# A change to a kernel

A Trainium2 kernel in raw Bass. Each change is traced through the code before it is run; then its result is given, and at the end why.

## The inputs

From the reference program:

~~~python
kernel_name = 'mk_adaln_attn_ffn_d1_seqx_r8_0d0b8c'
~~~

The reference program's inputs, by name, type and shape:

~~~text
x: float32 [64, 32, 512]
itok_B_0_15: int32 [64]
condB_codebook: float32 [64]
L0_cond_weights: float32 [16, 32, 32]
L0_attn_Wq: float32 [512, 4096]
L0_attn_bq: float32 [4096]
L0_attn_Wk: float32 [512, 4096]
L0_attn_bk: float32 [4096]
L0_attn_Wv: float32 [512, 4096]
L0_attn_bv: float32 [4096]
L0_attn_Wo: float32 [4096, 512]
L0_attn_bo: float32 [512]
L0_attn_gq: float32 [4096]
L0_attn_gk: float32 [4096]
L0_cond2_weight: float32 [512, 512]
L0_cond2_scale_log: float32 [512, 4, 1]
L0_cond2_lora_A: float32 [64, 512]
L0_cond2_lora_B: float32 [512, 64]
L0_ffn_A: float32 [8, 16, 512]
L0_ffn_B: float32 [8, 512, 16]
L0_ffn_Wr: float32 [8, 512]
L0_ffn_br: float32 [8]
~~~

## The kernel

This version passes the check below. Parts that the changes do not touch are left out, as marked.

~~~python
from contextlib import ExitStack
import concourse.bass as bass
from concourse import mybir
F32 = mybir.dt.float32
F32R = mybir.dt.float32r
I32 = mybir.dt.int32
ALU = mybir.AluOpType
ACT = mybir.ActivationFunctionType
AX = mybir.AxisListType.X
P = 128
B, C, D = 64, 32, 512
KI = D // P
TOK = B * C
HALF = TOK // 2
NT = TOK // P
NB = P // C
NCH = 4
TC = NT // NCH
CH = TC * P
# ... lines 20 to 30 left out
E_ = 8
R_ = 16
LR = E_ * R_ + E_
OUT_SCALE = E_ * (32.0 / R_)
# ... lines 35 to 43 left out
STEPS = NCH * NP
# ... lines 45 to 58 left out
def build(nc, x_nat, x_tr, cond_w, cond_idx, codebook, wqk, wv_in, wo_in, vecs, bo, w2, scale_log,
# ... lines 60 to 62 left out
    with ExitStack() as ctx:
        def sb(name, shape, dt=F32):
            return ctx.enter_context(nc.sbuf_tensor(name, shape, dt))
        def sem(name):
            return ctx.enter_context(nc.semaphore(name))
# ... lines 68 to 71 left out
        br_sb = sb("br_sb", [P, E_])
# ... lines 73 to 107 left out
        with ExitStack() as mem_b:
            small = mem_b.enter_context(nc.sbuf_tensor("small", [P, 1536], F32))
            b_part_hi = mem_b.enter_context(nc.sbuf_tensor("b_part_hi", [P, D], F32R))
            weights_b = mem_b.enter_context(nc.sbuf_tensor("weights_b", [P, 2624], F32))
# ... lines 112 to 124 left out
        x_in = {c: t[:, k * 2048:(k + 1) * 2048].rearrange("p (t f) -> p t f", t=TC)
# ... lines 126 to 136 left out
        update = (qreg[:, 1024:2048], accr[:, 2048:3072])
# ... lines 138 to 147 left out
        pt = weights_b[:, 0:2048].rearrange("p (a h t n) -> p a h t n", a=2, h=2, t=TC)
        vb_first = qreg[:, 3072:4096].rearrange("p (t n) -> p t n", t=TC)
        vb = [values_b[:, k:k + 2, :].rearrange("p a n -> p (a n)").rearrange("p (t n) -> p t n", t=TC) for k in (2, 0)]
        wo_raw = (accr[:, 3072:4096], accr[:, 2048:3072])
        xr = [accr[:, k:k + 2048].rearrange("p (i n) -> p i n", i=KI) for k in (0, 2048)]
        awr_sb = small[:, 0:KI * LR].rearrange("p (i n) -> p i n", i=KI)
        b_sb = small[:, 0:D]
        lowmat = small[:, KI * LR:2 * KI * LR].rearrange("p (i n) -> p i n", i=KI)
# ... lines 156 to 158 left out
        lex = small[:, 1124:1156].rearrange("p (t e) -> p t e", t=TC)
        rl = weights_b[:, 2048:2048 + TC * LR].rearrange("p (t n) -> p t n", t=TC)
# ... lines 161 to 164 left out
        bank = [ctx.enter_context(nc.psum_tensor(f"bank{i}", [P, 512], F32)) for i in range(8)]
        def bank_a(s):
            return bank[4 - 4 * (s % 2)]
        def bank_b(s):
            return bank[5 - 4 * (s % 2)]
        def bank_c(s):
            return bank[6 - 4 * (s % 2)]
        def values(b):
            return vb_first if b in (1, 3) else vb[b % 2]
        def pv_bank(b, r):
            return bank[4 + 2 * (b % 2) + r]
        def pv_part(b, r, h):
            return pv_bank(b, r)[:, h * 256:(h + 1) * 256].rearrange("p (t n) -> p t n", t=TC)
        def ot_part(o, r):
            return o.rearrange("p (t r n) -> p r t n", t=TC, r=2)[:, r]
        def mix_bank(g, r):
            return bank[4 * (g == 1) + r]
        def mix_block(q, j):
            src = bank[0][q * C:(q + 1) * C, :].rearrange("p (m t j) -> p j t m", m=C // NB, j=NB)[:, j]
            return mixw[j * C:(j + 1) * C, :, j * C + q:(j + 1) * C:NB], src
        ld_cond = sem("ld_cond")
        ld_x = [sem(f"ld_x{c}") for c in range(NCH)]
# ... lines 187 to 196 left out
        ld_res = [sem("ld_res0"), sem("ld_res1")]
        iota_done = sem("iota_done")
        warm_ready = sem("warm_ready")
        const_done = sem("const_done")
        mix_zero = sem("mix_zero")
        mix_raw = sem("mix_raw")
        mix_done = sem("mix_done")
        onehot_done = sem("onehot_done")
        vec_ready = sem("vec_ready")
        chain = sem("chain")
        mixed = sem("mixed")
        x_act = sem("x_act")
        x_dve = sem("x_dve")
        t_hi = sem("t_hi")
        t_lo = sem("t_lo")
        p_done = {j: sem(f"p{j}_done") for j in range(1, 8)}
        a1_kept = sem("a1_kept")
        a2_kept = sem("a2_kept")
        a3_kept = sem("a3_kept")
        c11_done = sem("c11_done")
        c12_done = sem("c12_done")
        c21_done = sem("c21_done")
        c22_done = sem("c22_done")
        gq_lo = sem("gq_lo")
        gq_hi = sem("gq_hi")
        sq_ready = sem("sq_ready")
        acc_done = sem("acc_done")
        scored = sem("scored")
        kept = sem("kept")
        spilled = sem("spilled")
        w_hi = {g: sem(f"w{g}_hi") for g in (1, 6, 7, 3, 4)}
        w_lo = {g: sem(f"w{g}_lo") for g in (1, 6, 7, 3, 4)}
        s_added = {g: sem(f"s{g}_added") for g in (1, 2, 3, 4)}
        v_hi = {j: sem(f"v{j}_hi") for j in range(1, 8)}
        v_lo = {j: sem(f"v{j}_lo") for j in range(1, 8)}
        sv_added = {g: sem(f"sv{g}_added") for g in (1, 2, 3, 4)}
        v_stored = {c: sem(f"v_stored{c}") for c in (11, 12, 21, 22)}
        lora_done = sem("lora_done")
        lora_used = sem("lora_used")
        w_eff_done = sem("w_eff_done")
        stat_done = sem("stat_done")
        var_ready = sem("var_ready")
        std_ready = sem("std_ready")
        rqk_ready = sem("rqk_ready")
        pt_zero = sem("pt_zero")
        sm_scaled = sem("sm_scaled")
        sm_shift = sem("sm_shift")
        sm_exp = sem("sm_exp")
        sm_rinv = sem("sm_rinv")
        p_ready = sem("p_ready")
        pt_ready = sem("pt_ready")
        pv_done = sem("pv_done")
        o_hi = sem("o_hi")
        o_lo = sem("o_lo")
        wo_hi = sem("wo_hi")
        wo_lo = sem("wo_lo")
        o_done = sem("o_done")
        o_sum = sem("o_sum")
        res_done = sem("res_done")
        low_raw = sem("low_raw")
# ... lines 257 to 262 stand in the diff
        lowt_raw = sem("lowt_raw")
        lowt_done = sem("lowt_done")
        lowt_lo = sem("lowt_lo")
        b_hi = sem("b_hi")
        b_lo = sem("b_lo")
        fin_raw = sem("fin_raw")
        fin_done = sem("fin_done")
        stored = sem("stored")
        def sq_q_lo(s):
            return 4 * s + 1
        def sq_k_hi(s):
            return 4 * s + 2
        def sq_k_lo(s):
            return 4 * s + 3
        def sq_q_hi(s):
            return 4 * s + 4
        SQ_DIRECT = 8
        N_SQ = 4 * N_QK
        def sq_slot(count):
            return sqst[:, (count - 1 - SQ_DIRECT) % 3, :]
        def acc_of(kind, n):
            return acc[:, kind, n * CH:(n + 1) * CH]
        def quad(s):
            return (s - N_QK) // 4
        block = ctx.enter_context(nc.Block())
        @block.sync
        def _(sp):
            def load_x(c):
                sp.dma_start(x_in[c], x_nat[:, c * TC:(c + 1) * TC, :]).then_inc(ld_x[c], 16)
            sp.dma_start(cw, cond_w).then_inc(ld_cond, 16)
            load_x(0)
            load_x(2)
            sp.dma_start(wraw[:, 0:1024], wqk[0]).then_inc(ld_raw, 16)
            load_x(1)
            load_x(3)
            sp.dma_start(br_sb[:, :], br).then_inc(ld_ffn, 16)
            sp.dma_start(bo_sb[:, :], bo).then_inc(ld_ffn, 16)
            def load_raw(h):
                sp.wait_ge(w_lo[1], h)
                sp.wait_ge(w_lo[4], h)
                sp.wait_ge(s_added[3], h)
                sp.wait_ge(s_added[4], h)
                sp.dma_start(wraw[:, 0:1024], wqk[h]).then_inc(ld_raw, 16)
            load_raw(1)
            sp.wait_ge(mixed, 4 * KI)
            sp.wait_ge(t_lo, 16)
            sp.dma_start(qv[0], w2[:, 0:1024]).then_inc(ld_quant[0], 16)
            sp.dma_start(la[0], lora_a).then_inc(ld_quant[0], 16)
            sp.dma_start(lbt[0], lora_bt).then_inc(ld_quant[0], 16)
            def load_v_raw(g, half):
                if g == 0 and half == 0:
                    sp.wait_ge(w_lo[1], H)
                    sp.wait_ge(w_lo[4], H)
                    sp.wait_ge(s_added[3], H)
                    sp.wait_ge(s_added[4], H)
                elif g == 0:
                    for k in (6, 7, 3):
                        sp.wait_ge(w_lo[k], H)
                elif half == 0:
                    sp.wait_ge(v_lo[1], g)
# ... lines 323 to 327 left out
                sp.dma_start(wraw[:, half * 1024:(half + 1) * 1024], wv_in[g][:, half * 1024:(half + 1) * 1024])\
                  .then_inc(ld_vraw[half], 16)
# ... lines 330 to 347 left out
            def load_scores(q):
# ... lines 349 to 351 left out
                sp.dma_start(sc[q % 2].rearrange("p (a n) -> p a n", a=8),
                             spill[8 * g:8 * g + 8, :, c * TC * C:(c + 1) * TC * C].rearrange("a p n -> p a n"))\
                  .then_inc(ld_sc[q % 2], 16)
            def load_v(b):
# ... lines 356 to 358 left out
                sp.dma_start(values(b), v_spill[p, c * TC:(c + 1) * TC].rearrange("t p n -> p t n"))\
# ... lines 360 to 422 left out
            for b in range(2, STEPS, 2):
# ... lines 424 to 444 left out
                if c >= 1 and p == 14 and c + 1 < NCH:
                    load_res(c + 1)
            for i in range(KI):
                store_out(NCH - 1, i)
            sp.wait_ge(stored, 16 * NCH * KI)
        @block.tensor
        def _(pe):
            def warm_up(count):
                for _ in range(count):
                    pe.matmul(bank[7][:, 0:P], rqk[:, 0:P], rqk[:, 0:P], start=True, stop=True)
# ... lines 455 to 458 left out
            for m in range(C // NB):
                for q in range(NB):
                    ins = pe.matmul(bank[0][q * C:(q + 1) * C, m * B:(m + 1) * B], cw[:, (NB * m + q) * C:(NB * m + q + 1) * C],
                                    onehot, start=True, stop=True)
            ins.then_inc(mix_raw, 1)
            for i in range(8):
                q = i % NB
                pe.matmul(bank[7][q * C:(q + 1) * C, 0:B], cw[:, i * C:(i + 1) * C], onehot, start=True, stop=True)
            warm_up(7)
            def mix(g):
                n, kt = g // 2, g % 2
                for r, (c, i) in enumerate(((n, kt), (n + 2, kt), (n + 2, kt + 2), (n, kt + 2))):
# ... lines 471 to 474 left out
                    for t in range(TC):
                        ins = pe.matmul(mix_bank(g, r)[:, t * P:(t + 1) * P], x_in[c][:, t, i * P:(i + 1) * P],
                                        mixw[:, c * TC + t, :], start=True, stop=True)
                    ins.then_inc(mixed, 1)
            def lora(ob):
                pe.matmul(bank[7 if ob % 2 else 3][:, :], lbt[ob // 2][:, ob * P:(ob + 1) * P], la[ob // 2],
# ... lines 481 to 569 left out
            def scores(h):
                dst = bank[3 + 4 * (h % 2)]
# ... lines 572 to 579 left out
                for n in range(NCH):
                    s, part = 2 * h + n % 2, ("lo", "hi")[n // 2]
                    q, k = blk["q_" + part, s % (3 if part == "lo" else 2)], blk["k_" + part, s % 2]
                    for t in range(TC):
                        for j in range(NB):
                            cols = slice(t * P + j * C, t * P + (j + 1) * C)
                            at = (n * TC + t) * C
# ... lines 587 to 589 left out
            def norm_sums():
                pe.wait_ge(acc_done, N_SQ - SQ_DIRECT)
                pe.wait_ge(kept, H)
                for t in range(NT):
                    for j in range(NB):
                        cols = slice(t * P + j * C, t * P + (j + 1) * C)
                        pe.matmul(bank[3][j * C:(j + 1) * C, t:t + 1], acc[:, 0, cols], ones[:, 0:1], start=True, stop=True)
                for j in range(NB):
                    keys = acc[:, 1, :].rearrange("p (t n) -> p t n", t=NT)[:, :, j * C:(j + 1) * C]
                    ins = pe.matmul(bank[7][j * C:(j + 1) * C, :].rearrange("p (t k) -> p t k", t=NT), ones[:, 0:C], keys,
# ... lines 600 to 629 left out
            def pv(b):
# ... lines 631 to 643 left out
                if c >= 1 and p == 4:
                    pe.wait_ge(rl_kept, 2 * c)
# ... lines 646 to 649 left out
                for h in range(2):
                    for t in range(TC):
                        for d in range(2):
                            for r in range(2):
                                rows = slice(r * 64, (r + 1) * 64)
                                out = pv_bank(b, r)[d * 64:(d + 1) * 64, (h * TC + t) * 64:(h * TC + t + 1) * 64]
# ... lines 656 to 682 left out
            def project_out(b, outputs=range(KI)):
# ... lines 684 to 687 left out
                for i in outputs:
# ... lines 689 to 693 left out
                    for h in range(2):
                        col = h * D + i * P
                        for wpart, opart in ((0, 0), (0, 1), (1, 0)):
                            ins = pe.matmul(bank[i][:, :], wo_slot(p)[:, wpart, col:col + P], ot[:, b % 2, opart, h, :],
# ... lines 698 to 703 left out
            def low_product(half):
                pe.wait_ge(w_eff_done, 2)
                pe.wait_ge(ld_awr, 16)
                for i in (2 * half, 2 * half + 1):
                    for ob in range(KI):
                        at = (ob % 2) * D + i * P
                        ins = pe.matmul(bank[4 + half][:, (i % 2) * LR:(i % 2 + 1) * LR], qf[ob // 2][:, at:at + P],
                                        awr_sb[:, ob, :], start=(ob == 0), stop=(ob == KI - 1))
                ins.then_inc(low_raw, 1)
            def job_bank(c, k):
                return bank[(7, 4, 5, 6, 7, 4, 5)[k] if c == NCH - 1 else (4, 5, 4, 4, 5, 4, 5)[k]]
            def low_rank(c, half):
                pe.wait_ge(res_done, KI * (c + 1))
                pe.wait_ge(low_ready, 2)
                for t in (2 * half, 2 * half + 1):
                    for i in range(KI):
                        ins = pe.matmul(job_bank(c, half)[:, (t % 2) * LR:(t % 2 + 1) * LR],
                                        xr[c % 2][:, i, t * P:(t + 1) * P], lowmat[:, i, :],
                                        start=(i == 0), stop=(i == KI - 1))
                ins.then_inc(rl_done, 1)
            def low_rank_last():
                c = NCH - 1
                pe.wait_ge(fin_done, KI * c)
                for i in range(KI):
                    pe.wait_ge(res_done, KI * c + i + 1)
                    for t in range(TC):
                        ins = pe.matmul(job_bank(c, t // 2)[:, (t % 2) * LR:(t % 2 + 1) * LR],
                                        xr[c % 2][:, i, t * P:(t + 1) * P], lowmat[:, i, :],
                                        start=(i == 0 and t % 2 == 0), stop=(i == KI - 1), skip_group_check=True)
                        if i == KI - 1 and t % 2 == 1:
                            ins.then_inc(rl_done, 1)
            def transpose_low(c):
                pe.wait_ge(low_scaled, c + 1)
                for t in range(TC):
                    ins = pe.transpose(job_bank(c, 2)[:, t * P:(t + 1) * P], rl[:, t, 0:E_ * R_], ident[:, :])
                ins.then_inc(lowt_raw, 1)
            def expert(c, i, parts=((0, 0), (1, 0), (0, 1))):
                for bp, lp in parts:
                    if i == 0 and (bp, lp) == (0, 0):
                        pe.wait_ge(b_lo, 1)
                        pe.wait_ge(lowt_done, c + 1)
                    if i == 0 and lp == 1:
                        pe.wait_ge(lowt_lo, c + 1)
                    ins = pe.matmul(job_bank(c, 3 + i)[:, :], b_part[bp][:, i * P:(i + 1) * P], low_t[lp],
                                    start=((bp, lp) == (0, 0)), stop=(lp == 1), skip_group_check=True)
                if parts[-1] == (0, 1):
                    ins.then_inc(fin_raw, 1)
            project_out(0, (3, 2, 0, 1))
            for b in range(2, STEPS, 2):
                c, p = b // NP, b % NP
                pv(b)
                pv(b + 1)
                project_out(b - 1)
                pe.wait_ge(o_lo, 2 * b + 2)
                if b == 4:
                    low_product(0)
                    low_product(1)
                if c >= 1:
                    if p == 2:
                        low_rank(c - 1, 0)
                        low_rank(c - 1, 1)
                    if p == 6:
                        transpose_low(c - 1)
                    if p in (8, 10):
                        expert(c - 1, p - 8)
                        expert(c - 1, p - 7)
                project_out(b)
            def hold(count):
                for _ in range(count):
# ... lines 773 to 779 stand in the diff
                expert(NCH - 1, i, ((0, 0), (1, 0)))
            for i in range(2):
                expert(NCH - 1, i, ((0, 1),))
            for i in range(2, KI):
                expert(NCH - 1, i)
        @block.scalar
        def _(act):
            act.dma_start(idx_i[:, :], cond_idx).then_inc(ld_cond, 16)
            act.dma_start(cb[:, :], codebook).then_inc(ld_code, 16)
            act.dma_start(sl[:, :], scale_log).then_inc(ld_code, 16)
            act.dma_start(vec[:, :, :], vecs).then_inc(ld_vec, 16)
            act.wait_ge(const_done, 1)
            act.activation(qn[:, 0:1], ones[:, 0:1], ACT.Copy)
            def split_qk(g, h):
                col, n, src = {1: (0, 512, 0), 6: (1024, 512, 1024), 7: (2048, 256, 1536), 3: (2560, 256, 1792),
                               4: (3072 + 512 * (h % 2), 256, 768)}[g]
                if g in (1, 4):
                    act.wait_ge(ld_raw, 16 * (h + 1))
                else:
                    act.wait_ge(s_added[{6: 2, 7: 3, 3: 4}[g]], h + 1)
                if g == 4:
                    if h >= 2:
                        act.wait_ge(p_done[4], 2 * h - 2)
                elif h >= 1:
                    act.wait_ge(p_done[{1: 2, 6: 5, 7: 7, 3: 3}[g]], 2 * h)
                act.activation(wa[:, col:col + n], wraw[:, src:src + n], ACT.Copy).then_inc(w_hi[g], 1)
            def split_v(j, q):
                if j in (1, 2):
                    act.wait_ge(ld_vraw[0], 16 * (q + 1))
                elif j == 4:
                    act.wait_ge(ld_vraw[1], 16 * (q + 1))
                else:
                    act.wait_ge(sv_added[{6: 2, 5: 1, 7: 3, 3: 4}[j]], q + 1)
                if q >= 1:
                    act.wait_ge(p_done[j], N_QK + 4 * q)
                elif j == 1:
                    act.wait_ge(p_done[2], N_QK)
                elif j == 2:
                    act.wait_ge(p_done[4], N_QK - 2)
                elif j == 5:
                    act.wait_ge(p_done[5], N_QK)
                elif j == 6:
                    act.wait_ge(scored, H - 1)
                elif j == 7:
                    act.wait_ge(p_done[3], N_QK)
                else:
                    act.wait_ge(scored, H)
                act.activation(wv[:, WV[j]:WV[j] + 512], v_raw[j], ACT.Copy).then_inc(v_hi[j], 1)
            act.wait_ge(mix_zero, 1)
            act.wait_ge(mix_raw, 1)
            for q in (2, 3):
                for j in range(NB):
                    dst, src = mix_block(q, j)
                    act.activation(dst, src, ACT.Copy).then_inc(mix_done, 1)
            def x_blocks(g):
                n, kt = g // 2, g % 2
                cols = slice(n * CH, (n + 1) * CH)
                act.wait_ge(mixed, 4 * g + 1)
                act.activation(xs_hi[:, 0, kt, cols], mix_bank(g, 0)[:, :], ACT.Copy).then_inc(x_act, 1)
                act.wait_ge(mixed, 4 * g + 2)
                if g >= 2:
                    act.wait_ge(x_dve, 7 * (g - 2) + 4)
                act.activation(b12[g], mix_bank(g, 1)[:, :], ACT.Copy).then_inc(x_act, 1)
                act.wait_ge(mixed, 4 * g + 3)
                act.activation(xs_hi[:, 2, kt, cols], mix_bank(g, 2)[:, :], ACT.Copy).then_inc(x_act, 1)
                act.wait_ge(mixed, 4 * g + 4)
                act.activation(xs_hi[:, 1, kt, cols], mix_bank(g, 3)[:, :], ACT.Copy).then_inc(x_act, 1)
            def x_differences(g):
                n, kt = g // 2, g % 2
                cols = slice(n * CH, (n + 1) * CH)
                for j, slot, made in ((1, 5, 2), (3, 7, 4), (2, 6, 5), (4, 4, 7)):
                    act.wait_ge(x_dve, 7 * g + made)
                    act.activation(xs_hi[:, slot - 1, kt, cols], tt[g % 2][j], ACT.Copy).then_inc(t_hi, 1)
            def keep_a1(s):
# ... lines 854 to 858 left out
                else:
                    act.activation(a1, bank_a(s)[:, :], ACT.Copy).then_inc(a1_kept, 1)
            def keep_a2(s):
# ... lines 862 to 866 left out
                else:
                    act.activation(a2[s % 2], bank_a(s)[:, :], ACT.Copy).then_inc(a2_kept, 1)
            def keep_a3(s):
# ... lines 870 to 874 left out
                else:
                    act.activation(a3, bank_a(s)[:, :], ACT.Copy).then_inc(a3_kept, 1)
            def square(count, kind, n, src, bias):
# ... lines 878 to 883 left out
                if bias is None:
                    act.activation(dst, src, ACT.Square).then_inc(sq_ready, 1)
                else:
                    act.activation(dst, src, ACT.Square, bias=bias, scale=1.0).then_inc(sq_ready, 1)
            def gain(name, s, ready):
                q = blk[name, s % (3 if name == "q_lo" else 2)]
                act.activation(q, q, ACT.Copy, scale=vec[:, s // 2, 3:4]).then_inc(ready, 1)
# ... lines 891 to 953 left out
            def split_o(p):
# ... lines 955 to 964 left out
                act.activation(wo_slot(p)[:, 0, :], wo_raw[p % 2], ACT.Copy).then_inc(wo_hi, 1)
# ... lines 966 to 979 left out
            for s in range(N_QK, N_ST):
# ... lines 981 to 999 left out
                if r == 2 and q + 1 < QUADS:
                    split_v(2, q + 1)
                if s == N_ST - 1:
                    for b in range(2):
                        out_hi(b, 0)
                        out_hi(b, 1)
                act.wait_ge(p_done[4], s + 1)
                if s == N_QK:
                    act.wait_ge(acc_done, N_SQ - SQ_DIRECT)
                else:
                    act.wait_ge(v_stored[21], 16 * (s - N_QK))
                act.activation(v_out[21], bank_a(s)[:, :], ACT.Copy).then_inc(c21_done, 1)
                if r == 3 and q + 1 < QUADS:
                    split_v(4, q + 1)
                if s == N_ST - 4:
                    for j in (6, 5, 7, 3):
                        act.wait_ge(v_lo[j], QUADS)
                    act.activation(weights_b[:, 0:2048], ones[:, 0:1].broadcast_to([P, 2048]), ACT.Copy, scale=0.0)\
                       .then_inc(pt_zero, 1)
                if s == N_ST - 2:
                    split_o(0)
                if s == N_QK + 1:
                    act.wait_ge(var_ready, 1)
                    act.activation(qn[:, :], qv1n[:, :], ACT.Sqrt).then_inc(std_ready, 1)
                    act.wait_ge(var_ready, 2)
                    act.activation(kn, kv, ACT.Sqrt).then_inc(std_ready, 1)
            def low_keep(half):
                act.wait_ge(low_raw, half + 1)
                act.activation(lowmat[:, 2 * half:2 * half + 2, :], bank[4 + half][:, 0:2 * LR].rearrange("p (i n) -> p i n", i=2),
                               ACT.Copy).then_inc(low_ready, 1)
            def expert_exp(c):
                act.wait_ge(logit_shift, c + 1)
                act.activation(lex, lex, ACT.Exp).then_inc(logit_exp, 1)
            def keep_lowt(c):
                act.wait_ge(lowt_raw, c + 1)
                if c >= 1:
                    act.wait_ge(fin_raw, KI * c)
                act.activation(low_t[0], bank[5 if c == NCH - 1 else 4][:, :], ACT.Copy).then_inc(lowt_done, 1)
            split_o(1)
            exponent(1)
            split_o(2)
            for b in range(2, STEPS, 2):
                c, p = b // NP, b % NP
                out_hi(b, 0)
                out_hi(b, 1)
                if b + 1 < NP:
                    split_o(b + 1)
                out_hi(b + 1, 0)
                out_hi(b + 1, 1)
                if b == 4:
                    low_keep(0)
                    low_keep(1)
                if b == 12:
                    act.wait_ge(ld_ffn, 48)
                    act.activation(b_part[0], b_sb, ACT.Copy).then_inc(b_hi, 1)
                if b + 2 < NP:
                    split_o(b + 2)
                if c >= 1 and p == 2:
                    expert_exp(c - 1)
                if c >= 1 and p == 6:
# ... lines 1060 to 1065 stand in the diff
        def _(pool):
            pool.memset(rqk[:, 0:P], 1.0).then_inc(warm_ready, 1)
            pool.iota(row_i[:, :], pattern=[[0, 1]], base=0, channel_multiplier=1).then_inc(iota_done, 1)
            pool.memset(ones[:, :], 1.0).then_inc(const_done, 1)
            pool.memset(mixw, 0.0).then_inc(mix_zero, 1)
            pool.memset(ident[:, :], 0.0).then_inc(const_done, 1)
            pool.wait_ge(const_done, 2)
            pool.affine_select(out=ident[:, :], in_=ident[:, :], compare_op=ALU.not_equal, fill=1.0,
                               base=0, pattern=[[-1, P]], channel_multiplier=1).then_inc(const_done, 1)
            def add_qk(k, h):
                a11, a12, a21, a22 = (wraw[:, i * 256:(i + 1) * 256] for i in range(4))
                s2, s1, s3, s4 = (wraw[:, 1024 + i * 256:1280 + i * 256] for i in range(4))
                if k == 1:
                    pool.wait_ge(ld_raw, 16 * (h + 1))
                    if h >= 1:
                        pool.wait_ge(w_lo[6], h)
                    pool.tensor_tensor(s1, a21, a22, ALU.add).then_inc(s_added[1], 1)
                if k == 2:
                    pool.wait_ge(s_added[1], h + 1)
                    pool.tensor_tensor(s2, s1, a11, ALU.subtract).then_inc(s_added[2], 1)
                if k == 3:
                    if h >= 1:
                        pool.wait_ge(w_lo[7], h)
                    pool.tensor_tensor(s3, a11, a21, ALU.subtract).then_inc(s_added[3], 1)
                if k == 4:
                    pool.wait_ge(s_added[2], h + 1)
                    if h >= 1:
                        pool.wait_ge(w_lo[3], h)
                    pool.tensor_tensor(s4, a12, s2, ALU.subtract).then_inc(s_added[4], 1)
            def add_v(q, parts=(1, 2)):
                a11, a12, a21, a22 = (wraw[:, i * 512:(i + 1) * 512] for i in range(4))
                s2, s1, s3, s4 = (s_v[:, i * 512:(i + 1) * 512] for i in range(4))
                if 1 in parts:
                    pool.wait_ge(ld_vraw[0], 16 * (q + 1))
                    pool.wait_ge(ld_vraw[1], 16 * (q + 1))
                    if q == 0:
                        pool.wait_ge(w_eff_done, 1)
                    else:
                        for j in (6, 5, 7, 3):
                            pool.wait_ge(v_lo[j], q)
                    pool.tensor_tensor(s1, a21, a22, ALU.add).then_inc(sv_added[1], 1)
                    pool.wait_ge(sv_added[1], q + 1)
                    pool.tensor_tensor(s2, s1, a11, ALU.subtract).then_inc(sv_added[2], 1)
                if 2 in parts:
                    pool.tensor_tensor(s3, a11, a21, ALU.subtract).then_inc(sv_added[3], 1)
                    pool.wait_ge(sv_added[2], q + 1)
                    pool.tensor_tensor(s4, a12, s2, ALU.subtract).then_inc(sv_added[4], 1)
            for k in (1, 2, 3, 4):
                add_qk(k, 0)
            def t_low(g):
                n, kt = g // 2, g % 2
                cols = slice(n * CH, (n + 1) * CH)
                for i, (j, slot) in enumerate(((1, 5), (3, 7), (2, 6), (4, 4))):
                    pool.wait_ge(t_hi, 4 * g + i + 1)
                    pool.tensor_tensor(xs_lo[:, slot - 1, kt, cols], tt[g % 2][j], xs_hi[:, slot - 1, kt, cols].bitcast(F32),
                                       ALU.subtract).then_inc(t_lo, 1)
            def add_square(count, kind, n):
                if count <= SQ_DIRECT:
                    return
                pool.wait_ge(sq_ready, count)
# ... lines 1126 to 1128 left out
                pool.tensor_tensor(a, a, sq_slot(count), ALU.add).then_inc(acc_done, 1)
# ... lines 1130 to 1155 left out
            def scale_scores(q):
# ... lines 1157 to 1159 left out
                keys = rqk[:, c * TC * C:(c + 1) * TC * C].unsqueeze(1).broadcast_to([P, 8, TC * C])
                pool.tensor_tensor(v, v, keys, ALU.mult).then_inc(sm_scaled, 1)
            def normalise(q):
                pool.wait_ge(sm_rinv, q + 1)
                v = sc[q % 2].rearrange("p (m k) -> p m k", k=C)
                pool.tensor_tensor(v, v, rinv[:, :].unsqueeze(2).broadcast_to([P, C, C]), ALU.mult).then_inc(p_ready, 1)
# ... lines 1166 to 1194 left out
        def _(dve):
            chained = [0]
            def link(ins):
                chained[0] += 1
                ins.then_inc(chain, 1)
                dve.wait_ge(chain, chained[0])
# ... lines 1201 to 1205 left out
            def low_qk(g, h):
                col, n, src = {1: (0, 512, 0), 6: (1024, 512, 1024), 7: (2048, 256, 1536), 3: (2560, 256, 1792),
                               4: (3072 + 512 * (h % 2), 256, 768)}[g]
                dve.wait_ge(w_hi[g], h + 1)
                dve.tensor_tensor(wa[:, col + n:col + 2 * n], wraw[:, src:src + n], wa[:, col:col + n].bitcast(F32),
# ... lines 1211 to 1219 left out
            def code_steps():
# ... lines 1221 to 1226 left out
                link(dve.tensor_tensor(thr_t[:, 0:NCODE - 1], cb[:, 1:NCODE], cb[:, 0:NCODE - 1], ALU.add))
# ... lines 1228 to 1236 left out
            def code_scales(part):
                if part == 1:
                    for coef in TAYLOR[4:]:
                        link(dve.scalar_tensor_tensor(out=ep[:, :], in0=ep[:, :], scalar=coef, in1=er[:, :], op0=ALU.add, op1=ALU.mult))
                    link(dve.tensor_scalar(ep[:, :], ep[:, :], 1.0, None, ALU.add))
                    link(dve.tensor_scalar(ek[:, :], ek[:, :], 127.0, 8388608.0, ALU.add, ALU.mult))
# ... lines 1243 to 1247 left out
                link(dve.tensor_scalar(ek[:, :], sl[:, :], LOG2E, MAGIC, ALU.mult, ALU.add))
                link(dve.tensor_scalar(ek[:, :], ek[:, :], MAGIC, None, ALU.subtract))
                link(dve.scalar_tensor_tensor(out=er[:, :], in0=ek[:, :], scalar=-LN2_HI, in1=sl[:, :], op0=ALU.mult, op1=ALU.add))
                link(dve.scalar_tensor_tensor(out=er[:, :], in0=ek[:, :], scalar=-LN2_LO, in1=er[:, :], op0=ALU.mult, op1=ALU.add))
                link(dve.tensor_scalar(ep[:, :], er[:, :], TAYLOR[0], None, ALU.mult))
                for coef in TAYLOR[1:4]:
                    link(dve.scalar_tensor_tensor(out=ep[:, :], in0=ep[:, :], scalar=coef, in1=er[:, :], op0=ALU.add, op1=ALU.mult))
            dve.wait_ge(mix_raw, 1)
            dve.wait_ge(mix_zero, 1)
            for q in (0, 1):
                for j in range(NB):
                    dst, src = mix_block(q, j)
                    dve.tensor_copy(dst, src).then_inc(mix_done, 1)
            def x_blocks(g):
# ... lines 1262 to 1264 left out
                def low(slot, src):
                    dve.tensor_tensor(xs_lo[:, slot - 1, kt, cols], src, xs_hi[:, slot - 1, kt, cols].bitcast(F32),
# ... lines 1267 to 1283 left out
            def normalised(ob):
                half, at = ob // 2, slice((ob % 2) * D, (ob % 2 + 1) * D)
                rows, kept = qv[half][:, at], update[half][:, at]
                dve.wait_ge(lora_done, ob + 1)
                dve.tensor_scalar(kept, bank[7 if ob % 2 else 3][:, :], LORA_SCALE, None, ALU.mult).then_inc(lora_used, 1)
                dve.wait_ge(lora_used, ob + 1)
                link(dve.tensor_tensor(rows, rows, kept, ALU.add))
                v = rows.rearrange("p (g n) -> p g n", g=G)
                link(dve.tensor_tensor(v, v, grec[:, ob * G:(ob + 1) * G].unsqueeze(2).broadcast_to([P, G, P]), ALU.mult))
            def first_level(half):
                link(dve.tensor_scalar(qf[half], qv[half], 0.0, cb[:, 0:1], ALU.mult, ALU.add))
            def level(half, t):
                link(dve.tensor_scalar(qm, qv[half], thr[:, t + 1:t + 2], step[:, t:t + 1], ALU.is_gt, ALU.mult))
                link(dve.tensor_tensor(qf[half], qf[half], qm, ALU.add))
            def straight_through(half):
                link(dve.tensor_tensor(qf[half], qf[half], qv[half], ALU.subtract))
                link(dve.tensor_tensor(qf[half], qf[half], qv[half], ALU.add))
            def effective(half):
                v = qf[half].rearrange("p (m n) -> p m n", n=P)
                scales = gscale[:, 8 * half:8 * half + 8].unsqueeze(2).broadcast_to([P, 8, P])
                link(dve.tensor_tensor(v, v, scales, ALU.mult))
                dve.tensor_tensor(qf[half], qf[half], update[half], ALU.add).then_inc(w_eff_done, 1)
            def keep_scores(h):
# ... lines 1307 to 1311 left out
                dve.tensor_copy(stage, bank[3 + 4 * (h % 2)][:, :]).then_inc(kept, 1)
            def block_11(s):
# ... lines 1314 to 1325 left out
                dve.tensor_tensor(dst, bank_c(s)[:, :], a1, ALU.add).then_inc(c11_done, 1)
            def block_22(s):
# ... lines 1328 to 1337 left out
                dve.tensor_tensor(dst, bank_b(s)[:, :], a3, ALU.add).then_inc(c22_done, 1)
            def block_12(s):
# ... lines 1340 to 1349 left out
                dve.tensor_tensor(dst, bank_b(s)[:, :], a2[s % 2], ALU.add).then_inc(c12_done, 1)
# ... lines 1351 to 1424 left out
            def root_step(a, y, z):
                link(dve.tensor_tensor(z, y, y, ALU.mult))
                link(dve.scalar_tensor_tensor(out=z, in0=z, scalar=-0.5, in1=a, op0=ALU.mult, op1=ALU.mult))
                link(dve.scalar_tensor_tensor(out=y, in0=z, scalar=1.5, in1=y, op0=ALU.add, op1=ALU.mult))
            def variances():
                dve.wait_ge(stat_done, 1)
                dve.wait_ge(spilled, 16 * H)
                dve.tensor_scalar(qv1n[:, :], bank[3][:, 0:NT], 1.0 / INNER, EPS, ALU.mult, ALU.add).then_inc(var_ready, 1)
                dve.tensor_scalar(kv, bank[7][:, :], 1.0 / INNER, EPS, ALU.mult, ALU.add).then_inc(var_ready, 1)
# ... lines 1434 to 1439 left out
            def key_norms():
                root_step(kv, kn, kn2)
                dve.tensor_tensor(rqk[:, :].rearrange("p (t k) -> p t k", k=C), kn.rearrange("p (t k) -> p t k", k=C),
                                  qn[:, :].unsqueeze(2).broadcast_to([P, NT, C]), ALU.mult).then_inc(rqk_ready, 1)
            def shift(q):
# ... lines 1445 to 1447 left out
                dve.tensor_tensor(v, v, mx[:, :].unsqueeze(2).broadcast_to([P, C, C]), ALU.subtract).then_inc(sm_shift, 1)
            def invert(q):
# ... lines 1450 to 1453 left out
                link(dve.tensor_reduce(rsum[:, :], v, AX, ALU.add))
                dve.reciprocal(rinv[:, :], rsum[:, :]).then_inc(sm_rinv, 1)
            def transpose_p(b):
# ... lines 1457 to 1462 left out
                for j in range(NB):
                    rows = slice(j * C, (j + 1) * C)
                    src = sc[q % 2][rows, (b % 4) * 256:(b % 4 + 1) * 256].rearrange("p (h t k) -> p h t k", h=2, t=TC)
                    ins = dve.transpose(pt[rows, b % 2, :, :, j * C:(j + 1) * C], src)
                ins.then_inc(pt_ready, 1)
            def out_lo(b, r):
                dve.wait_ge(o_hi, 2 * b + r + 1)
                for h in range(2):
                    ins = dve.scalar_tensor_tensor(out=ot_part(ot[:, b % 2, 1, h, :], r), in0=pv_part(b, r, h),
                                                   scalar=vec[:, 2 * (b % NP) + h, 2:3],
                                                   in1=ot_part(ot[:, b % 2, 0, h, :].bitcast(F32), r),
                                                   op0=ALU.add, op1=ALU.subtract)
                ins.then_inc(o_lo, 1)
            taken = 0
            for s in range(N_QK, N_ST):
                u = s - N_QK
                block_22(s)
                if s + 1 < N_ST:
                    block_11(s + 1)
                if u == 1:
                    variances()
                if u == 2:
                    dve.wait_ge(ld_quant[1], 48)
                    normalised(2)
                if u == 29:
                    invert(0)
                if levels_v(s):
                    level(1, taken)
                    taken += 1
                if u == 30:
                    transpose_p(0)
                    transpose_p(1)
                if u == 31:
                    out_lo(0, 0)
                    out_lo(0, 1)
                    transpose_p(2)
                    transpose_p(3)
                block_12(s)
                if u == 2:
                    normalised(3)
                    first_level(1)
                if u == 3:
                    norms()
                if u == 4:
                    key_norms()
                for _ in range(levels_v(s) - 1):
                    level(1, taken)
                    taken += 1
                if u == 28:
                    shift(0)
                if u == 29:
                    straight_through(1)
                    effective(1)
                if u == 30:
                    shift(1)
            out_lo(1, 0)
            out_lo(1, 1)
            invert(1)
            assert taken == NCODE - 1
            def residual(c, outputs=range(KI)):
                dve.wait_ge(ld_res[c % 2], 16 * (c // 2 + 1))
                if c == 0:
                    dve.wait_ge(ld_ffn, 32)
                for i in outputs:
                    dve.wait_ge(o_sum, KI * c + i + 1)
                    a = xr[c % 2][:, i, :]
                    dve.scalar_tensor_tensor(out=a, in0=bank[i][:, :], scalar=bo_sb[:, i:i + 1], in1=a,
# ... lines 1530 to 1542 stand in the diff
                dve.wait_ge(logit_exp, c + 1)
                link(dve.tensor_reduce(lsum, lex, AX, ALU.add))
                link(dve.reciprocal(linv, lsum))
# ... lines 1546 to 1551 stand in the diff
                dve.wait_ge(lowt_done, c + 1)
                dve.tensor_tensor(low_t[1], bank[5 if c == NCH - 1 else 4][:, :], low_t[0].bitcast(F32), ALU.subtract)\
                   .then_inc(lowt_lo, 1)
            def add_expert(c, i):
                dve.wait_ge(fin_raw, KI * c + i + 1)
                a = xr[c % 2][:, i, :]
                src = bank[(6, 7, 4, 5)[i] if c == NCH - 1 else 4 + i % 2]
                dve.tensor_tensor(a, src[:, :], a, ALU.add).then_inc(fin_done, 1)
            for b in range(2, STEPS, 2):
                c, p = b // NP, b % NP
                out_lo(b, 0)
                out_lo(b, 1)
                if b + 2 < STEPS:
                    transpose_p(b + 2)
                if p == 0:
                    residual(c - 1, (0, 1))
                if b + 2 < STEPS:
                    transpose_p(b + 3)
                if p == 0:
                    residual(c - 1, (2, 3))
                if c >= 1 and p == 4:
                    expert_scores(c - 1)
                out_lo(b + 1, 0)
                out_lo(b + 1, 1)
                if c >= 1 and p == 2:
                    keep_low(c - 1, 0)
                    keep_low(c - 1, 1)
                    logits(c - 1)
                if c >= 1 and p == 6:
                    keep_lowt_lo(c - 1)
                if c >= 1 and p in (8, 10):
                    add_expert(c - 1, p - 8)
                    add_expert(c - 1, p - 7)
                if b % 4 == 2 and b // 4 + 2 < NG:
                    shift(b // 4 + 2)
# ... lines 1587 to 1594 stand in the diff
            for i in range(KI):
                add_expert(NCH - 1, i)
def kernel(**inputs):
    import numpy as np
    import concourse.bacc as bacc
    from concourse.bass_utils import run_bass_kernel_spmd
    a = {k: np.asarray(v) for k, v in inputs.items()}
    x = a["x"].reshape(NT, P, D)
    cols = lambda v: v.reshape(-1, P).T
    slices = lambda w: w.reshape(KI, P, -1).transpose(1, 0, 2)
    wq, wk = (a[f"L0_attn_W{n}"].reshape(KI, P, H, DH).transpose(2, 1, 0, 3) for n in "qk")
    wv = a["L0_attn_Wv"].reshape(KI, P, QUADS, 2, 2 * DH).transpose(2, 1, 3, 0, 4).reshape(QUADS, P, -1)
    wo = a["L0_attn_Wo"].reshape(NP, 2, DH, D).transpose(0, 2, 1, 3).reshape(NP, P, -1)
    laid = {
        "x_nat": x.transpose(1, 0, 2),
        "x_tr": slices(x.reshape(TOK, D).T),
        "cond_w": a["L0_cond_weights"].transpose(0, 2, 1).reshape(S16, -1),
        "cond_idx": np.broadcast_to(a["itok_B_0_15"], (S16, B)),
        "codebook": np.broadcast_to(a["condB_codebook"], (P, NCODE)),
        "wqk": np.concatenate([wq, wk], axis=2).reshape(H, P, -1),
        "wv": wv,
        "wo": wo,
        "vecs": np.stack([cols(a[f"L0_attn_{n}"]) for n in ("bq", "bk", "bv", "gq", "gk")], axis=2),
        "bo": cols(a["L0_attn_bo"]),
        "w2": slices(a["L0_cond2_weight"]).reshape(P, -1),
        "scale_log": slices(a["L0_cond2_scale_log"].reshape(D, G)).reshape(P, -1),
        "lora_a": a["L0_cond2_lora_A"],
        "lora_bt": a["L0_cond2_lora_B"].T,
        "awr": slices(np.concatenate([a["L0_ffn_A"].reshape(E_ * R_, D).T, a["L0_ffn_Wr"].T], axis=1)),
        "bmat": a["L0_ffn_B"].transpose(0, 2, 1).reshape(E_ * R_, D),
        "br": np.broadcast_to(a["L0_ffn_br"], (P, E_)),
    }
    nc = bacc.Bacc("TRN2", target_bir_lowering=False, num_devices=1)
    arrays, args = {}, []
    for name, v in laid.items():
        v = np.ascontiguousarray(v)
        arrays[f"in_{name}"] = v
        args.append(nc.dram_tensor(f"in_{name}", v.shape, mybir.dt.from_np(v.dtype), kind="ExternalInput").ap())
    out = nc.dram_tensor("out_t", (P, KI, TOK), F32, kind="ExternalOutput").ap()
    build(nc, *args, out)
    r = run_bass_kernel_spmd(nc, [arrays], core_ids=[0])
    got = r.results[0]["out_t"]
    return got.transpose(1, 0, 2).reshape(D, TOK).T.reshape(B, C, D)
~~~

## The check

Each version is built for the chip and then run in the instruction-level simulator with its race detector on. The run must end, and the outputs must be finite and agree with the reference within bounds. A version can fail by a data race, a semaphore race, a deadlock, NaN or inf, wrong values, a read of memory that it has not written, or a refusal by the build. The simulator fills memory that was never written with NaN and refuses most reads of bytes that still belong to an earlier tile.

## Change 1, to the kernel above

~~~diff
--- before.py
+++ after.py
@@ -257,6 +257,7 @@
         low_ready = sem("low_ready")
         rl_done = sem("rl_done")
         rl_kept = sem("rl_kept")
+        logit_kept = sem("logit_kept")
         logit_shift = sem("logit_shift")
         logit_exp = sem("logit_exp")
         low_scaled = sem("low_scaled")
@@ -773,7 +774,7 @@
                     pe.matmul(bank[0][:, :], wo_slot(NP - 1)[:, 0, 0:P], ot[:, 1, 0, 0, :], start=True, stop=True)
             project_out(STEPS - 1)
             low_rank_last()
-            hold(12)
+            hold(9)
             transpose_low(NCH - 1)
             hold(3)
             for i in range(2):
@@ -1060,6 +1061,10 @@
                     keep_lowt(c - 1)
                 if b % 4 == 2 and b // 4 + 2 < NG:
                     exponent(b // 4 + 2)
+            for half in range(2):
+                act.wait_ge(logit_kept, half + 1)
+                src = bank[(7, 4)[half]][:, 0:2 * LR].rearrange("p (t n) -> p t n", t=2)
+                act.activation(rl[:, 2 * half:2 * half + 2, 0:E_ * R_], src[:, :, 0:E_ * R_], ACT.Copy).then_inc(rl_kept, 1)
             expert_exp(NCH - 1)
             keep_lowt(NCH - 1)
         @block.gpsimd
@@ -1530,13 +1535,20 @@
                                              op0=ALU.add, op1=ALU.add).then_inc(res_done, 1)
             def keep_low(c, half):
                 dve.wait_ge(rl_done, 2 * c + half + 1)
-                src = bank[(7, 4)[half] if c == NCH - 1 else 4 + half]
-                dve.tensor_copy(rl[:, 2 * half:2 * half + 2, :], src[:, 0:2 * LR].rearrange("p (t n) -> p t n", t=2))\
-                   .then_inc(rl_kept, 1)
+                dve.tensor_copy(rl[:, 2 * half:2 * half + 2, :],
+                                bank[4 + half][:, 0:2 * LR].rearrange("p (t n) -> p t n", t=2)).then_inc(rl_kept, 1)
             def logits(c):
-                dve.wait_ge(rl_kept, 2 * c + 2)
-                logit = rl[:, :, E_ * R_:LR]
-                link(dve.tensor_tensor(lex, logit, br_sb[:, :].unsqueeze(1).broadcast_to([P, TC, E_]), ALU.add))
+                if c == NCH - 1:
+                    for half in range(2):
+                        dve.wait_ge(rl_done, 2 * c + half + 1)
+                        src = bank[(7, 4)[half]][:, 0:2 * LR].rearrange("p (t n) -> p t n", t=2)
+                        dve.tensor_tensor(lex[:, 2 * half:2 * half + 2, :], src[:, :, E_ * R_:LR],
+                                          br_sb[:, :].unsqueeze(1).broadcast_to([P, 2, E_]), ALU.add).then_inc(logit_kept, 1)
+                    dve.wait_ge(logit_kept, 2)
+                else:
+                    dve.wait_ge(rl_kept, 2 * c + 2)
+                    logit = rl[:, :, E_ * R_:LR]
+                    link(dve.tensor_tensor(lex, logit, br_sb[:, :].unsqueeze(1).broadcast_to([P, TC, E_]), ALU.add))
                 link(dve.tensor_reduce(lmx, lex, AX, ALU.max))
                 dve.tensor_tensor(lex, lex, lmx.unsqueeze(2).broadcast_to([P, TC, E_]), ALU.subtract).then_inc(logit_shift, 1)
             def expert_scores(c):
@@ -1546,6 +1558,8 @@
                 link(dve.scalar_tensor_tensor(out=lex, in0=lex, scalar=OUT_SCALE,
                                               in1=linv.unsqueeze(2).broadcast_to([P, TC, E_]),
                                               op0=ALU.mult, op1=ALU.mult))
+                if c == NCH - 1:
+                    dve.wait_ge(rl_kept, 2 * c + 2)
                 low = rl[:, :, 0:E_ * R_].rearrange("p t (e r) -> p t e r", e=E_)
                 dve.tensor_tensor(low, low, lex.unsqueeze(3).broadcast_to([P, TC, E_, R_]), ALU.mult).then_inc(low_scaled, 1)
             def keep_lowt_lo(c):
@@ -1587,8 +1601,6 @@
                 if b % 4 == 0 and b // 4 + 1 < NG:
                     invert(b // 4 + 1)
             residual(NCH - 1)
-            keep_low(NCH - 1, 0)
-            keep_low(NCH - 1, 1)
             logits(NCH - 1)
             expert_scores(NCH - 1)
             keep_lowt_lo(NCH - 1)
~~~

### Trace

1. Hunks in order.
- New semaphore `logit_kept`.
- PE: `hold(12)` becomes `hold(9)`; dummy matmuls into `bank[0]`.
- ACT: after its loop, two copies from `bank[7]` and `bank[4]` to `rl[:, 2*half:2*half+2, 0:128]`. Each waits on `logit_kept` and increments `rl_kept`.
- DVE `keep_low`: the last-chunk bank choice is gone.
- DVE `logits`: for c = 3, two adds read PSUM straight into halves of `lex`, increment `logit_kept`, then wait for 2. Other chunks are as before.
- DVE `expert_scores`: for c = 3, a wait `rl_kept >= 8`.
- DVE tail: both `keep_low(NCH - 1, …)` calls are removed.

2. Shapes and operands. LR = 8·16 + 8 = 136, so `0:2 * LR` is 272 fp32 columns, inside a 512-column bank. The view is [P, 2, 136]. ACT takes `[:, :, 0:128]` into [P, 2, 128] of `rl`. DVE takes `[:, :, 128:136]`, [P, 2, 8], plus `br_sb` broadcast to [P, 2, 8], into `lex[:, 2*half:2*half+2, :]`. TC = 16/4 = 4, so `lex` has 32 columns and the halves cover t = 0..3. The DVE add has one PSUM input and one SBUF input. The Trainium skill's PSUM page limits a VectorE instruction to one tensor input from PSUM, and that is kept. ACT may read PSUM, and all dtypes are fp32.

3. Does the data sit in these banks? `job_bank(3, k)` is `(7, 4, 5, 6, 7, 4, 5)[k]`. `low_rank_last` uses k = t // 2: t = 0, 1 go to bank 7, t = 2, 3 to bank 4, at columns (t % 2)·136. This matches `(7, 4)[half]`. Its increments come at i = 3: at t = 1 `rl_done` goes from 6 to 7, at t = 3 to 8. DVE waits 2·3 + 0 + 1 = 7, then 8. At 7 bank 7 is finished, while PE may still write bank 4, which DVE does not touch before 8.

4. Removed block. The `keep_low` calls carried waits `rl_done >= 7` and `>= 8`; the new `logits` carries both. They also incremented `rl_kept` to 7 and 8; ACT now does. The old wait `rl_kept >= 8` in `logits` is replaced by `logit_kept >= 2` for `lex` and by the later wait for `rl`. Columns 128:136 of `rl` are not refreshed for c = 3. Is there a reader? The c = 3 branch does not read them, `expert_scores` uses 0:128, and so does `transpose_low`. No stale logit is used.

5. Do ACT and DVE collide on a bank? First half: DVE reads bank 7 and posts `logit_kept` 1 on completion; ACT then reads bank 7 while DVE may read bank 4. Second half: ACT reads bank 4 only after `logit_kept` is 2, when DVE's read of bank 4 is complete. DVE next works on `lex` in SBUF. PE's final matmuls into bank 4 can overlap ACT only on bank 7, since ACT's bank 4 read follows DVE's wait for 8. The hold matmuls go to bank 0.

6. Is bank 0 free for nine holds? `low_rank_last` waited for `res_done` up to 16, so `residual(3)` has read banks 0 to 3. No later printed instruction reads bank 0. The count only pads PE time, since `transpose_low(3)` has its own wait `low_scaled >= 4`.

7. When does PE overwrite 7 and 4 again? `transpose_low(3)` writes k = 2, bank 5. `expert(3, 0)` writes bank 6, `expert(3, 1)` bank 7, `expert(3, 2)` bank 4. All come after `low_scaled` 4. That increment follows DVE's wait `rl_kept >= 8`, hence both ACT reads, and DVE's own PSUM reads precede it through `logit_kept >= 2`. Closed for both readers.

8. WAR and WAW on `rl`, now that ACT writes it. The last earlier touches are DVE's `keep_low(2, …)`, the in-place scaling that posts `low_scaled` 3, and PE's transposes of chunk 2. PE waits for `low_scaled` 3 and then posts `lowt_raw` 3; ACT waits for that in `keep_lowt(2)` and runs its tail later. The range is `weights_b` columns 2048 to 2591, while `pt` ends at 2048; no overlap.

9. RAW on `rl`. The scaling for c = 3 reads `low` after `dve.wait_ge(rl_kept, 2 * c + 2)` = 8. Six increments come from chunks 0, 1, 2, and two from ACT, so 8 needs both copies. The wait stands before the multiply that reads and overwrites `rl`.

10. `lex`. Old users are `expert_exp(2)`, whose `logit_exp` 3 DVE waited for, and DVE's own scaling multiply, whose `low_scaled` 3 went through PE and ACT to `lowt_done` 3, awaited in `keep_lowt_lo(2)`. The new halves are disjoint. The maximum reduction reads `lex` after `logit_kept >= 2`, so both same-engine writes are visible; the DRAIN warning for VectorE is met by that semaphore. The subtraction follows a `link`, and `expert_exp(3)` waits for `logit_shift` 4.

11. Could `rl_kept` be met by the wrong increment, with two engines raising it? PE waits in `pv` at c = 1, 2, 3 for 2, 4, 6. ACT's increments 7 and 8 follow `logit_kept`, which follows `rl_done` 7, which PE issues after all those waits. DVE's increments to 6 were awaited in `logits(2)`. So ACT's come strictly later. `logit_kept` is raised by one engine only, whose queue the Trainium skill calls strict FIFO, to 1 then 2. ACT's first wait therefore stands for the bank 7 add.

12. Is there a cycle? ACT waits for `logit_kept` 1 and 2; DVE reaches them needing only `residual(3)` and `rl_done`, both upstream of ACT's tail. DVE then posts `logit_shift` 4 without ACT's copies. ACT copies twice, runs Exp, posts `logit_exp` 4. DVE continues, finds `rl_kept` 8, scales, posts `low_scaled` 4. PE transposes, ACT keeps bank 5 after `lowt_raw` 4 and `fin_raw` 12, already reached for three chunks. DVE's `keep_lowt_lo(3)` follows. Nothing loops back.

13. Semaphore space. The printed names come to roughly 115, and the left-out declarations span ten lines, so one more likely fits. `logit_kept` is declared before any use.

14. Values. ACT Copy of fp32 carries the same numbers the DVE copy did, and the logit sum is the same addition read from PSUM instead of SBUF. For c < 3, `keep_low` uses `bank[4 + half]`, which agrees with `job_bank(c, 0)` = 4 and `job_bank(c, 1)` = 5.

15. Weighing. No fault was found. The riskiest new access is ACT's read of banks 7 and 4 beside DVE's reads and PE's writes; `act.wait_ge(logit_kept, half + 1)` closes it on one side and `dve.wait_ge(rl_kept, 2 * c + 2)` before `low_scaled` on the other. The forecast is that the version passes.

Verdict before the run: it passes the check (chance of passing: 93 in 100).

### Result

The version passed the check. It also gave the right result on a Trainium2 chip.

## Why change 1 passed

A near version failed with a data race:

~~~text
PsumBankConflict: PSUM bank conflict (core 0): Activation READ(bank7) and the earlier DVE READ(bank7) both use PSUM bank 7, partitions 0-31, and nothing orders them: the earlier instruction is DVE instruction #1486 and engine Activation is only synchronized with DVE instructions through #1485.
Prior Instruction I-21444 : DVE TensorTensor wait:S[rl_done]>=7 out=[dt.float32@small_set+1124:[[1536, 128], [1, 16]]] in=[dt.float32@bank7_set+128:[[512, 128], [136, 2], [1, 8]], dt.float32@br_sb_set:[[8, 128], [0, 2], [1, 8]]] op=AluOpType.add  update:S[chain]++1
[cut]
~~~

From that version to this one:

~~~diff
--- before.py
+++ after.py
@@ -258,4 +258,5 @@
         rl_done = sem("rl_done")
         rl_kept = sem("rl_kept")
+        logit_kept = sem("logit_kept")
         logit_shift = sem("logit_shift")
         logit_exp = sem("logit_exp")
@@ -1062,5 +1063,5 @@
                     exponent(b // 4 + 2)
             for half in range(2):
-                act.wait_ge(rl_done, 2 * (NCH - 1) + half + 1)
+                act.wait_ge(logit_kept, half + 1)
                 src = bank[(7, 4)[half]][:, 0:2 * LR].rearrange("p (t n) -> p t n", t=2)
                 act.activation(rl[:, 2 * half:2 * half + 2, 0:E_ * R_], src[:, :, 0:E_ * R_], ACT.Copy).then_inc(rl_kept, 1)
@@ -1542,6 +1543,7 @@
                         dve.wait_ge(rl_done, 2 * c + half + 1)
                         src = bank[(7, 4)[half]][:, 0:2 * LR].rearrange("p (t n) -> p t n", t=2)
-                        link(dve.tensor_tensor(lex[:, 2 * half:2 * half + 2, :], src[:, :, E_ * R_:LR],
-                                               br_sb[:, :].unsqueeze(1).broadcast_to([P, 2, E_]), ALU.add))
+                        dve.tensor_tensor(lex[:, 2 * half:2 * half + 2, :], src[:, :, E_ * R_:LR],
+                                          br_sb[:, :].unsqueeze(1).broadcast_to([P, 2, E_]), ALU.add).then_inc(logit_kept, 1)
+                    dve.wait_ge(logit_kept, 2)
                 else:
                     dve.wait_ge(rl_kept, 2 * c + 2)
~~~

The riskiest place is bank 7, and then bank 4. DVE's add reads columns 128:136 of each 136-column block, while ACT's copy reads columns 0:128 of the same blocks. The columns are disjoint, but the bank and quadrants are the same. The Trainium skill's PSUM page counts two engines reading one bank × quadrant at once as a collision, even at disjoint columns. That is the deciding rule, and the message enforces it.

`act.wait_ge(logit_kept, half + 1)` keeps it right. The increment sits on the DVE add itself, so ACT's read of bank 7 follows add 1 and its read of bank 4 follows add 2.

The near version had `act.wait_ge(rl_done, 2 * (NCH - 1) + half + 1)`. ACT and DVE then both started from PE's `rl_done` at 7. The add raised only `chain` through `link`, and ACT did not wait on that. The message names this pair: the DVE TensorTensor with `wait:S[rl_done]>=7` and `update:S[chain]++1`, against an Activation READ of bank 7, which knew DVE only through #1485, not #1486.

`dve.wait_ge(logit_kept, 2)` replaces the waits inside `link` before the max reduction reads `lex`. PE rewrites banks 7 and 4 only after `low_scaled` reaches 4, which follows `rl_kept` at 8 and so both ACT copies.

The trace in hindsight. The forecast was right. Step 5 decided it: it asked whether ACT and DVE meet in a bank and closed that with `logit_kept`. Step 7 closed PE's rewrite of banks 7 and 4, and step 10 the same-engine read of `lex`.

Recounted: `rl_done` 7 and 8, `rl_kept` 6 + 2 = 8, 272 columns per bank, `rl` at columns 2048 to 2591, `fin_raw` 12. The printed semaphore names come to 115 before the change and 116 with it. 

Step 13 rests partly on left-out declarations; the successful build settles that doubt. The pass also supports the absence of a cycle in step 12 and the mixed increments of `rl_kept` in step 11.

To carry over. When one PSUM bank's evacuation is split between ACT and DVE in the same quadrants, check that one engine's read is ordered after the other's, as here by a wait on a semaphore raised by the other's read, even for disjoint columns. A shared wait on the PE producer does not order the two readers.
